# A change to a kernel

A Trainium2 kernel in raw Bass. Each change is traced through the code before it is run; then its result is given, and at the end why.

## The inputs

From the reference program:

~~~python
kernel_name = 'mk_adj_ffn_d1_adj_r2_4bbfc5'
~~~

The reference program's inputs, by name, type and shape:

~~~text
x: float32 [10000, 128]
adj: float32 [10000, 10000]
L0_gnn_item_feat: float32 [10000, 128]
L0_gnn_W_item: float32 [128, 128]
L0_gnn_b_item: float32 [128]
L0_gnn_W_user: float32 [128, 128]
L0_gnn_b_user: float32 [128]
L0_ffn_gate_w: float32 [128, 8]
L0_ffn_gate_b: float32 [8]
L0_ffn_w1: float32 [8, 128, 512]
L0_ffn_b1: float32 [8, 512]
L0_ffn_w2: float32 [8, 512, 128]
L0_ffn_b2: float32 [8, 128]
~~~

## The kernel

This version passes the check below. Parts that the changes do not touch are left out, as marked.

~~~python
from contextlib import ExitStack
import concourse.bass as bass
from concourse import mybir
ALU = mybir.AluOpType
ACT = mybir.ActivationFunctionType
AX = mybir.AxisListType
F32 = mybir.dt.float32
F32R = mybir.dt.float32r
U32 = mybir.dt.uint32
HID = 128
USERS = 10000
ITEMS = 10000
TILES = 4
TP = 125
BLOCK = TILES * TP
BLOCKS = USERS // BLOCK
FULL = ITEMS // 128
REM = ITEMS - FULL * 128
CHUNKS = FULL + 1
SIZES = [7, 6, 7, 6, 7, 6, 7, 6, 7, 6, 7, 7]
GROUPS = len(SIZES)
FIRST = [sum(SIZES[:g]) for g in range(GROUPS)]
GMAX = max(SIZES)
RAW = 3
SPLIT = 2
PER_RAW = GROUPS // RAW
HALF = GROUPS // 2
assert sum(SIZES) == CHUNKS and BLOCKS * BLOCK == USERS
EXPERTS = 8
FF = 512
FC = FF // 128
CAP = -(-5 * USERS // (4 * EXPERTS))
SLOT_P = 98
UNIT = 4 * SLOT_P
UNITS_E = -(-CAP // UNIT)
SLOTS_E = UNITS_E * UNIT
SLOTS = EXPERTS * SLOTS_E
UNITS = EXPERTS * UNITS_E
BODY = 2 * UNITS_E
REC = 132
C_GATE, C_RSTD, C_NB, C_TOK = 128, 129, 130, 131
NO_TOKEN = 16384
DROPPED = 1.0e6
EPS = 1e-5
CLIP = 1.0e4
W2 = FC * HID + FC + 1
COLS = {}
_at = 0
for _name, _n in (("ident", 128), ("tri", TP), ("rev", TILES * EXPERTS), ("tok", TILES), ("w_item", HID),
                  ("w_user", HID), ("b_item", HID), ("gate_w", EXPERTS), ("gate_b", TILES * EXPERTS),
                  ("b_user", 1)):
    COLS[_name] = (_at, _at + _n)
    _at += _n
NCONST = _at
def build(nc, adj_m, adj_r, items_t, x, consts, w1, w2, rec_d, out):
    ctx = ExitStack()
    with ctx:
        def sb(name, shape, dt=F32):
            return ctx.enter_context(nc.sbuf_tensor(name, shape, dt))
        def sem(name):
            return ctx.enter_context(nc.semaphore(name))
        cst = sb("cst", [128, NCONST])
        def const(name, rows=128):
            a, b = COLS[name]
            return cst[0:rows, a:b]
        ident = const("ident")
# ... lines 67 to 74 left out
        xb = sb("xb", [TP, TILES, HID])
        xl = sb("xl", [TP, TILES, HID])
        xlT = sb("xlT", [128, BLOCK])
        sum_a = sb("sum_a", [128, BLOCK])
        gnn = sb("gnn", [128, BLOCK])
        rec = sb("rec", [TP, TILES, REC])
        x2 = sb("x2", [TP, TILES, HID])
        x2T = sb("x2T", [128, BLOCK])
        zeros = sb("zeros", [128, 2 * REC])
# ... lines 84 to 99 left out
        exs = sb("exs", [TP, TILES])
        wmask = sb("wmask", [TP, TILES, EXPERTS])
        best = sb("best", [TP, TILES])
# ... lines 103 to 106 left out
        pos1 = sb("pos1", [TP, TILES])
        drop = sb("drop", [TP, TILES])
        slotf = sb("slotf", [TP, TILES])
        slot = sb("slot", [TP, TILES], U32)
        tok = sb("tok", [TP, TILES])
        wb1 = early[:, 0:2 * FF].rearrange("p (r n) -> p r n", r=2)
        wb2 = early[:, 2 * FF:2 * FF + 2 * W2].rearrange("p (r n) -> p r n", r=2)
        tail_at = [0]
        rawf = raw[:, :, :].rearrange("p r n -> p (r n)")
        def tail(rows, ring, *shape):
            n = 1
            for s in shape:
                n *= s
            a = tail_at[0]
            tail_at[0] += ring * n
            assert tail_at[0] <= RAW * GMAX * BLOCK
            v = rawf[0:rows, a:a + ring * n]
            if len(shape) == 1:
                return v.rearrange("p (r a) -> p r a", r=ring)
            return v.rearrange("p (r a b) -> p r a b", r=ring, a=shape[0])
        hm = tail(128, 2, FC, UNIT)
        recq = tail(SLOT_P, 4, 4, REC)
        x2q = tail(SLOT_P, 2, 4, HID)
        x2qT = tail(128, 2, UNIT)
        yT = tail(128, 2, UNIT)
        y = tail(SLOT_P, 2, 4, HID)
        ypos = tail(SLOT_P, 1, 4 * HID)
        yneg = xl[0:SLOT_P, :, :].rearrange("p j d -> p (j d)").unsqueeze(1)
        ymask = x2[0:SLOT_P, :, :].rearrange("p j d -> p (j d)").unsqueeze(1)
        yout = tail(SLOT_P, 2, 4, HID)
        toki = sb("toki", [SLOT_P, 4, 4], U32)
        bank = [ctx.enter_context(nc.psum_tensor(f"bank{i}", [128, 512], F32)) for i in range(8)]
# ... lines 139 to 142 left out
        ps_mid, ps_in, ps_y, ps_out = bank[0:4], bank[4], bank[5], bank[6]
        consts_loaded = sem("consts_loaded")
        zeros_set = sem("zeros_set")
        x1_stored = sem("x1_stored")
        scattered = sem("scattered")
        rec_free = sem("rec_free")
        set_up = sem("set_up")
# ... lines 150 to 167 left out
        x1_ready = sem("x1_ready")
# ... lines 169 to 178 left out
        slots_ready = sem("slots_ready")
        dve_chain = sem("dve_chain")
        pool_x_chain = sem("pool_x_chain")
        pool_x1_chain = sem("pool_x1_chain")
        weights_loaded = [sem(f"weights_loaded{i}") for i in range(2)]
        recq_loaded = [sem(f"recq_loaded{i}") for i in range(4)]
        x2q_ready = sem("x2q_ready")
        x2q_turned = sem("x2q_turned")
        x2qT_ready = sem("x2qT_ready")
        mid_done = sem("mid_done")
# ... lines 189 to 193 left out
        yout_ready = sem("yout_ready")
# ... lines 195 to 199 left out
            def __init__(self, eng, s, per):
                self.eng, self.s, self.per, self.n, self.base = eng, s, per, 0, 0
            def round(self, r):
                assert self.n in (0, self.per), (self.n, self.per)
                self.n, self.base = 0, r * self.per
            def did(self, ins):
                ins.then_inc(self.s, 1)
                self.n += 1
            def link(self, ins):
                self.did(ins)
                self.eng.wait_ge(self.s, self.base + self.n)
        def blocks(eng, body):
            body(0)
            with eng.Fori(1, BLOCKS) as b:
                body(b)
        def steps(eng, step):
            for k in range(BODY):
                step(0, k, k)
            with eng.Fori(1, UNITS // BODY) as i:
                for k in range(BODY):
                    step(i, k, None)
            for s in range(UNITS, UNITS + 3):
                step(s // BODY, s % BODY, s)
        def has(at, lag):
            return at is None or 0 <= at - lag < UNITS
        def group_cols(g):
            return SIZES[g] * BLOCK
        def stored_by(n):
            return n * 32 + 16
        def loads(b, g):
            extra = 1 if g % RAW == (GROUPS - 1) % RAW else 0
            return (b * (PER_RAW + extra) + g // RAW + 1 + (1 if g == GROUPS - 1 else 0)) * 16
        def wait_on_dve(dve, s, n):
            dve.wait_ge(s, n)
            nc.vector.memset(carrier_dve[:, :], 0.0)
        def wait_on_pool(pool, s, n, cell=0):
            pool.wait_ge(s, n)
            return nc.gpsimd.tensor_tensor(carrier_pool[:, cell:cell + 1], ones[:, 0:1], ones[:, 0:1], ALU.add)
        block = ctx.enter_context(nc.Block())
        @block.sync
        def _(sp):
            x_rows = x.rearrange("(r j) d -> r (j d)", j=TILES)
            out_rows = out.rearrange("(r j) d -> r (j d)", j=TILES)
            parts = ((0, 112), (112, TP))
            def load_items(g):
                if g >= 2:
                    sp.wait_ge(h_product, g - 1)
                a = FIRST[g] * 128
                b = min(a + SIZES[g] * 128, ITEMS)
                sp.dma_start(items[:, g % 2, 0:b - a], items_t[:, a:b]).then_inc(items_loaded[g % 2], 16)
            def load_x(b):
                for lo, hi in parts:
                    sp.dma_start(xb[lo:hi, :, :].rearrange("p j d -> p (j d)"),
                                 x_rows[bass.ds(b * TP + lo, hi - lo), :]).then_inc(x_loaded, 16)
            def body(b):
                first = isinstance(b, int)
                for g in range(GROUPS):
                    if first:
                        load_items(g)
                    if not first or g >= RAW:
                        sp.wait_ge(lo_ready, b * GROUPS + g - RAW + 1)
                    last = g == GROUPS - 1
                    n = (SIZES[g] - last) * BLOCK
                    a = FIRST[g] * BLOCK
                    adj_b = adj_m[b] if first else adj_m[bass.ds(b, 1), :, :].rearrange("o p n -> (o p) n")
                    sp.dma_start(raw[:, g % RAW, 0:n], adj_b[:, a:a + n],
                                 max_dma_last_dim=16384).then_inc(raw_loaded[g % RAW], 16)
                    if last:
                        rem_b = adj_r[b] if first else adj_r[bass.ds(b, 1), :, :].rearrange("o p n -> (o p) n")
                        sp.dma_start(raw[0:REM, g % RAW, n:n + BLOCK], rem_b).then_inc(raw_loaded[g % RAW], 16)
                    if first and g == 3:
                        load_x(b)
                    if first and g == GROUPS - 1:
                        sp.wait_ge(x1_stored, stored_by(0))
                    if not first and g == 6:
                        sp.wait_ge(x1_ready, b)
                        load_x(b)
                        for lo, hi in parts:
                            sp.dma_start(out_rows[bass.ds((b - 1) * TP + lo, hi - lo), :],
                                         rec[lo:hi, :, 0:HID]).then_inc(x1_stored, 16)
            sp.dma_start(cst[:, :], consts).then_inc(consts_loaded, 16)
            blocks(sp, body)
            sp.wait_ge(x1_ready, BLOCKS)
            for lo, hi in parts:
                sp.dma_start(out_rows[(BLOCKS - 1) * TP + lo:(BLOCKS - 1) * TP + hi, :],
                             rec[lo:hi, :, 0:HID]).then_inc(x1_stored, 16)
            def load_weights(e, slot_, wait):
                if wait:
                    sp.wait_ge(yT_ready, (e - 1) * UNITS_E)
                w1_e = w1[bass.ds(e, 1), :, :].rearrange("o p n -> (o p) n")
                w2_e = w2[bass.ds(e, 1), :, :].rearrange("o p n -> (o p) n")
                sp.dma_start(wb1[:, slot_, :], w1_e).then_inc(weights_loaded[slot_], 16)
                sp.dma_start(wb2[:, slot_, :], w2_e).then_inc(weights_loaded[slot_], 16)
            rec_units = rec_d.rearrange("(r j) c -> r (j c)", j=4)
            def load_rec(q, k, wait):
                if wait:
                    sp.wait_ge(yout_ready, q - 3)
                sp.dma_start(recq[:, k % 4, :, :].rearrange("p j c -> p (j c)"),
                             rec_units[bass.ds(q * SLOT_P, SLOT_P), :]).then_inc(recq_loaded[k % 4], 16)
            sp.wait_ge(h_lo_ready, GROUPS)
            load_weights(0, 0, False)
            load_weights(1, 1, False)
            sp.wait_ge(rec_free, BLOCKS + 1)
            for k in range(BODY):
                load_rec(k, k, k >= 4)
            with sp.Fori(1, UNITS // BODY) as i:
                for k in range(BODY):
                    if k % UNITS_E == 2:
                        load_weights(i * 2 + k // UNITS_E, k // UNITS_E, True)
                    load_rec(i * BODY + k, k, True)
            for k in range(2):
                sp.wait_ge(sent[k], UNITS // 2 * 64)
        @block.scalar
        def _(act):
            act.wait_ge(zeros_set, 1)
            act.dma_start(rec_d.rearrange("(p a r) c -> p a (r c)", p=128, r=2),
                          zeros[:, :].unsqueeze(1).broadcast_to([128, SLOTS // 256, 2 * REC])
                          ).then_inc(x1_stored, 16)
            act.wait_ge(consts_loaded, 16)
            def h_high(g):
                act.wait_ge(h_biased, g + 1)
                a, n = FIRST[g] * HID, SIZES[g] * HID
                m = n - HID if g == GROUPS - 1 else n
                last = nc.scalar.copy(h_hi[:, a:a + m], h_raw[:, 0:m])
                if m < n:
                    last = nc.scalar.copy(h_hi[0:REM, a + m:a + n], h_raw[0:REM, m:n])
                last.then_inc(h_hi_ready, 1)
            def high(b, g):
                act.wait_ge(raw_loaded[g % RAW], loads(b, g))
                if not isinstance(b, int) or g >= SPLIT:
                    act.wait_ge(multiplied, b * GROUPS + g - SPLIT + 1)
                m = group_cols(g)
                nc.scalar.copy(a_hi[:, g % SPLIT, 0:m], raw[:, g % RAW, 0:m]).then_inc(hi_ready, 1)
# ... lines 333 to 351 left out
            def normalize_x1(n):
                act.wait_ge(norm_ready, n + 1)
                for j in range(TILES):
                    last = nc.scalar.activation(x2[:, j, :], rec[:, j, 0:HID], ACT.Identity,
                                                scale=rec[:, j, C_RSTD:C_RSTD + 1],
                                                bias=rec[:, j, C_NB:C_NB + 1])
                last.then_inc(x2_ready, 1)
            def take_x2(n):
                act.wait_ge(x2_turned, n + 1)
                nc.scalar.copy(x2T[:, :], ps_x[:, 0:BLOCK]).then_inc(x2T_ready, 1)
            def exps(n):
                act.wait_ge(shifted, n + 1)
                nc.scalar.activation(ex[:, :, :], lgm[:, :, :], ACT.Exp).then_inc(exp_done, 1)
            def body(b):
                first = isinstance(b, int)
                for g in range(GROUPS):
                    if first:
                        h_high(g)
                    high(b, g)
                    if not first:
                        {5: normalize_x1, 7: take_x2, 10: exps}.get(g, lambda n: None)(b - 1)
                    {8: normalize_x, 9: take_a, 10: take_xl}.get(g, lambda b: None)(b)
            blocks(act, body)
            normalize_x1(BLOCKS - 1)
            take_x2(BLOCKS - 1)
            exps(BLOCKS - 1)
            def bias_of(k, lag, col):
                return wb2[:, (k - lag) // UNITS_E % 2, FC * HID + col:FC * HID + col + 1]
            def step(i, k, at):
                s = i * BODY + k
                if has(at, 0):
                    act.wait_ge(x2q_turned, s + 1)
                    if at is None or at >= 2:
                        act.wait_ge(mid_done, (s - 1) * FC)
                    nc.scalar.copy(x2qT[:, k % 2, :], ps_in[:, 0:UNIT]).then_inc(x2qT_ready, 1)
                if has(at, 1):
                    if at is None or at - 1 >= 2:
                        act.wait_ge(y_done, s - 2)
                    for f in range(FC):
                        act.wait_ge(mid_done, (s - 1) * FC + f + 1)
                        nc.scalar.activation(hm[:, (k - 1) % 2, f, :], ps_mid[f][:, 0:UNIT], ACT.Relu,
                                             bias=bias_of(k, 1, f)).then_inc(hm_ready, 1)
                if has(at, 2):
                    act.wait_ge(y_done, s - 1)
                    if at is None or at - 2 >= 2:
                        act.wait_ge(y_turned, s - 3)
                    nc.scalar.activation(yT[:, k % 2, :], ps_y[:, 0:UNIT], ACT.Identity,
                                         bias=bias_of(k, 2, FC)).then_inc(yT_ready, 1)
            steps(act, step)
        @block.vector
        def _(dve):
            v = nc.vector
            chain = Chain(dve, dve_chain, 18)
            rev = const("rev", TP).rearrange("p (j e) -> p j e", j=TILES)
            gate_b = const("gate_b", TP).rearrange("p (j e) -> p j e", j=TILES)
            def each(t):
                return t[:, :].unsqueeze(2).broadcast_to([TP, TILES, EXPERTS])
            def h_bias(g):
                dve.wait_ge(h_product, g + 1)
                if g >= 1:
                    dve.wait_ge(h_lo_ready, g)
                n = SIZES[g]
                m = n - 1 if g == GROUPS - 1 else n
                for c0, c1 in ((0, 4), (4, m)):
                    last = v.tensor_tensor(
                        h_raw[:, c0 * HID:c1 * HID].rearrange("p (c d) -> p c d", d=HID),
                        ps_h[c0 // 4][:, 0:(c1 - c0) * HID].rearrange("p (c d) -> p c d", d=HID),
                        const("b_item").unsqueeze(1).broadcast_to([128, c1 - c0, HID]), ALU.add)
                if m < n:
                    last = v.tensor_tensor(h_raw[0:REM, m * HID:n * HID],
                                           ps_h[1][0:REM, (m - 4) * HID:(n - 4) * HID],
                                           const("b_item", REM), ALU.add)
                last.then_inc(h_biased, 1)
            def h_low(g):
                dve.wait_ge(h_hi_ready, g + 1)
                a, n = FIRST[g] * HID, SIZES[g] * HID
                m = n - HID if g == GROUPS - 1 else n
                last = v.tensor_tensor(h_lo[:, a:a + m], h_raw[:, 0:m], h_hi[:, a:a + m].bitcast(F32), ALU.subtract)
                if m < n:
                    last = v.tensor_tensor(h_lo[0:REM, a + m:a + n], h_raw[0:REM, m:n],
                                           h_hi[0:REM, a + m:a + n].bitcast(F32), ALU.subtract)
                last.then_inc(h_lo_ready, 1)
            def low(b, g):
                dve.wait_ge(hi_ready, b * GROUPS + g + 1)
                m = group_cols(g)
                v.tensor_tensor(a_lo[:, g % SPLIT, 0:m], raw[:, g % RAW, 0:m],
                                a_hi[:, g % SPLIT, 0:m].bitcast(F32), ALU.subtract).then_inc(lo_ready, 1)
# ... lines 439 to 445 left out
            def sum_gnn(n):
                dve.wait_ge(multiplied, (n + 1) * GROUPS)
                dve.wait_ge(a_taken, n + 1)
                v.tensor_tensor(gnn[:, :], acc_b[:, 0:BLOCK], sum_a[:, :], ALU.add).then_inc(gnn_ready, 1)
            def add_x(n):
                chain.round(n)
                dve.wait_ge(gnn_turned, n + 1)
                dve.wait_ge(x1_stored, stored_by(n))
                dve.wait_ge(rec_free, n + 1)
                v.scalar_tensor_tensor(out=rec[:, :, 0:HID],
                                       in0=ps_gnn[0:TP, :].rearrange("p (j d) -> p j d", j=TILES), scalar=0.0,
                                       in1=xb[:, :, :], op0=ALU.max, op1=ALU.add).then_inc(x1_ready, 1)
                dve.wait_ge(x1_ready, n + 1)
                for j in range(TILES):
                    last = v.bn_stats(st[:, j, :], rec[:, j, 0:HID])
                last.then_inc(stats_ready, 1)
            def choose(n):
                dve.wait_ge(logits_done, n + 1)
                chain.link(v.tensor_tensor(lg[:, :, :], ps_logit, gate_b, ALU.add))
                chain.link(v.tensor_reduce(mx[:, :], lg[:, :, :], AX.X, ALU.max))
                v.tensor_tensor(lgm[:, :, :], lg[:, :, :], each(mx), ALU.subtract).then_inc(shifted, 1)
                dve.wait_ge(shifted, n + 1)
                chain.link(v.scalar_tensor_tensor(out=wmask[:, :, :], in0=lgm[:, :, :], scalar=0.0, in1=rev,
                                                  op0=ALU.is_ge, op1=ALU.mult))
                chain.link(v.tensor_reduce(best[:, :], wmask[:, :, :], AX.X, ALU.max))
                chain.link(v.tensor_tensor(oh[:, :, :], rev, each(best), ALU.is_equal))
                chain.did(v.tensor_copy(run[:, 0, :], oh[:, 0, :]))
                chain.link(v.tensor_tensor(run[:, 1, :], oh[:, 0, :], oh[:, 1, :], ALU.add))
                chain.link(v.tensor_tensor(run[:, 2, :], run[:, 1, :], oh[:, 2, :], ALU.add))
                v.tensor_tensor(run[:, 3, :], run[:, 2, :], oh[:, 3, :], ALU.add).then_inc(run_ready, 1)
            def assign(n):
                dve.wait_ge(count_done, n + 1)
                dve.wait_ge(run_ready, n + 1)
                chain.link(v.tensor_tensor(place[:, :, :], run[:, :, :],
                                           ps_count.unsqueeze(1).broadcast_to([TP, TILES, EXPERTS]), ALU.add))
                chain.link(v.tensor_tensor(placed[:, :, :], place[:, :, :], oh[:, :, :], ALU.mult))
                chain.link(v.tensor_reduce(pos1[:, :], placed[:, :, :], AX.X, ALU.add))
                chain.did(v.tensor_scalar(drop[:, :], pos1[:, :], float(CAP), DROPPED, ALU.is_gt, ALU.mult))
                chain.did(v.scalar_tensor_tensor(out=slotf[:, :], in0=best[:, :], scalar=-float(SLOTS_E),
                                                 in1=pos1[:, :], op0=ALU.mult, op1=ALU.add))
                chain.did(v.tensor_tensor(counts[:, :], counts[:, :], run[:, 3, :], ALU.add))
                dve.wait_ge(exp_done, n + 1)
                chain.did(v.tensor_reduce(exs[:, :], ex[:, :, :], AX.X, ALU.add))
                chain.link(v.tensor_copy(rec[:, :, C_TOK:C_TOK + 1], tok[:, :].unsqueeze(2)))
                chain.did(v.reciprocal(rec[:, :, C_GATE:C_GATE + 1], exs[:, :].unsqueeze(2)))
                chain.did(v.tensor_scalar(tok[:, :], tok[:, :], float(BLOCK), None, ALU.add))
                v.scalar_tensor_tensor(out=slot[:, :], in0=slotf[:, :], scalar=float(SLOTS - 1),
                                       in1=drop[:, :], op0=ALU.add, op1=ALU.add).then_inc(slots_ready, 1)
            def body(b):
                first = isinstance(b, int)
                for g in range(GROUPS):
                    if first:
                        h_bias(g)
                        h_low(g)
                    low(b, g)
                    if not first:
                        {1: sum_gnn, 3: add_x, 9: choose, 11: assign}.get(g, lambda n: None)(b - 1)
                    if g == 6:
                        x_statistics(b)
            v.memset(zeros[:, :], 0.0).then_inc(zeros_set, 1)
            v.memset(rec[:, :, :], 0.0).then_inc(rec_free, 1)
            v.memset(ones[:, :], 1.0).then_inc(set_up, 1)
            v.memset(counts[:, :], 0.0).then_inc(set_up, 1)
            v.memset(neghalf[:, :], -0.5).then_inc(set_up, 1)
            v.memset(quarters[:, :], 0.25).then_inc(set_up, 1)
            dve.wait_ge(consts_loaded, 16)
            v.tensor_copy(tok[:, :], const("tok", TP)).then_inc(set_up, 1)
            dve.wait_ge(set_up, 5)
            blocks(dve, body)
            for stage in (sum_gnn, add_x, choose, assign):
                stage(BLOCKS - 1)
            def step(i, k, at):
                s = i * BODY + k
                if has(at, 0):
                    r = k % 4
                    dve.wait_ge(recq_loaded[r], (i * (BODY // 4) + k // 4 + 1) * 16)
                    if at is None or at >= 2:
                        dve.wait_ge(x2q_turned, s - 1)
                    for j in range(4):
                        last = v.tensor_scalar(x2q[:, k % 2, j, :], recq[:, r, j, 0:HID],
                                               recq[:, r, j, C_RSTD:C_RSTD + 1], recq[:, r, j, C_NB:C_NB + 1],
                                               ALU.mult, ALU.add)
                    last.then_inc(x2q_ready, 1)
                    if at is None or at >= 4:
                        dve.wait_ge(sent[k % 2], (i * (BODY // 2) + k // 2 - 1) * 64)
                    v.tensor_scalar(toki[:, r, :].unsqueeze(2), recq[:, r, :, C_TOK:C_TOK + 1],
                                    float(NO_TOKEN), None, ALU.add).then_inc(toki_ready, 1)
                if has(at, 3):
                    u, r = (k - 3) % 2, (k - 3) % 4
                    dve.wait_ge(y_turned, s - 2)
                    if at is None or at - 3 >= 2:
                        dve.wait_ge(yout_ready, s - 4)
                    yf = y[:, u, :, :].rearrange("p j d -> p (j d)")
                    v.tensor_tensor(y[:, u, :, :], ps_out[0:SLOT_P, :].rearrange("p (j d) -> p j d", j=4),
                                    recq[:, r, :, C_GATE:C_GATE + 1].broadcast_to([SLOT_P, 4, HID]),
                                    ALU.mult).then_inc(y_gated, 1)
                    dve.wait_ge(y_gated, s - 2)
                    v.tensor_scalar(ypos[:, 0, :], yf, 0.0, CLIP, ALU.max, ALU.min)
                    v.tensor_scalar(yneg[:, 0, :], yf, 0.0, -CLIP, ALU.min, ALU.max)
                    v.tensor_scalar(ymask[:, 0, :].bitcast(U32), yf, 0.0, 0.0, ALU.mult,
                                    ALU.not_equal).then_inc(y_parts, 1)
                    dve.wait_ge(y_parts, (s - 3) * 2 + 1)
                    v.tensor_tensor(ypos[:, 0, :], ypos[:, 0, :], yneg[:, 0, :], ALU.add).then_inc(y_parts, 1)
                    wait_on_dve(dve, y_parts, (s - 2) * 2)
                    v.copy_predicated(yf, ymask[:, 0, :].bitcast(U32), ypos[:, 0, :]).then_inc(y_ready, 1)
            steps(dve, step)
        @block.gpsimd
        def _(pool):
            p = nc.gpsimd
            def norm(sums, w, rstd, nb, chain, done):
                def cell(k):
                    return w[:, :, k:k + 1]
# ... lines 558 to 570 left out
            def norm_x(b):
                x_chain.round(b)
                if not isinstance(b, int):
                    pool.wait_ge(xl_ready, b)
                pool.wait_ge(x_stats, b + 1)
                norm(xst, xw, xrs[:, :].unsqueeze(2), xnb[:, :].unsqueeze(2), x_chain, x_norm)
            def norm_x1(n):
                x1_chain.round(n)
                pool.wait_ge(stats_ready, n + 1)
                norm(st, w, rec[:, :, C_RSTD:C_RSTD + 1], rec[:, :, C_NB:C_NB + 1], x1_chain, norm_ready)
            def scatter(n):
                wait_on_pool(pool, slots_ready, n + 1)
                for j in range(TILES):
                    p.indirect_dma_start(rec_d, bass.IndirectOffsetOnAxis(ap=slot[:, j:j + 1], axis=0),
                                         rec[:, j, :], None, bounds_check=SLOTS - 1,
                                         oob_is_err=False).then_inc(scattered, 16)
                wait_on_pool(pool, scattered, (n + 1) * (TILES * 16), 1).then_inc(rec_free, 1)
            pool.wait_ge(set_up, 5)
            norm_x(0)
            pool.wait_ge(x1_stored, stored_by(0))
            with pool.Fori(1, BLOCKS) as b:
                norm_x1(b - 1)
                norm_x(b)
                scatter(b - 1)
            norm_x1(BLOCKS - 1)
            scatter(BLOCKS - 1)
            pool.wait_ge(x1_stored, stored_by(BLOCKS))
            def step(i, k, at):
                s = i * BODY + k
                if has(at, 3):
                    u, r = (k - 3) % 2, (k - 3) % 4
                    pool.wait_ge(y_ready, s - 2)
                    if at is None or at - 3 >= 2:
                        pool.wait_ge(sent[u], (i * (BODY // 2) + (k - 3) // 2) * 64)
                    p.tensor_tensor(yout[:, u, :, :], y[:, u, :, :], recq[:, r, :, 0:HID],
                                    ALU.add).then_inc(yout_ready, 1)
                    pool.wait_ge(toki_ready, s - 2)
                    wait_on_pool(pool, yout_ready, s - 2, 2)
                    for j in range(4):
                        p.indirect_dma_start(out, bass.IndirectOffsetOnAxis(ap=toki[:, r, j:j + 1], axis=0),
                                             yout[:, u, j, :], None, bounds_check=USERS - 1,
                                             oob_is_err=False).then_inc(sent[u], 16)
            steps(pool, step)
        @block.tensor
        def _(pe):
            def h_chunks(g):
                pe.wait_ge(items_loaded[g % 2], 16 * (g // 2 + 1))
                if g >= 1:
                    pe.wait_ge(h_biased, g)
                for c in range(SIZES[g]):
                    m = REM if FIRST[g] + c == FULL else 128
                    last = nc.tensor.matmul(ps_h[c // 4][0:m, (c % 4) * HID:(c % 4 + 1) * HID],
                                            items[:, g % 2, c * 128:c * 128 + m], const("w_item"),
                                            start=True, stop=True)
                last.then_inc(h_product, 1)
# ... lines 626 to 657 left out
            def users(b):
                pe.wait_ge(xlT_ready, b + 1)
                nc.tensor.matmul(acc_b[:, 0:BLOCK], const("w_user"), xlT[:, :], start=False, stop=False)
# ... lines 661 to 678 left out
            def count(n):
                pe.wait_ge(run_ready, n + 1)
                nc.tensor.matmul(ps_count, const("tri", TP), run[:, 3, :], start=True, stop=False)
                nc.tensor.matmul(ps_count, ones[:, :], counts[:, :], start=False, stop=True).then_inc(count_done, 1)
            def body(b):
                first = isinstance(b, int)
                for g in range(GROUPS):
                    if first:
                        h_chunks(g)
                    group(b, g)
                    if not first:
                        {1: turn_gnn, 5: turn_x2, 7: logits, 9: count}.get(g, lambda n: None)(b - 1)
                    {8: turn_x, 10: users}.get(g, lambda b: None)(b)
            pe.wait_ge(consts_loaded, 16)
            pe.wait_ge(set_up, 5)
            blocks(pe, body)
            for stage in (turn_gnn, turn_x2, logits, count):
                stage(BLOCKS - 1)
            def step(i, k, at):
                s = i * BODY + k
                if has(at, 0):
                    pe.wait_ge(x2q_ready, s + 1)
                    if at is None or at >= 1:
                        pe.wait_ge(x2qT_ready, s)
                    for j in range(4):
                        last = nc.tensor.transpose(ps_in[:, j * SLOT_P:(j + 1) * SLOT_P], x2q[:, k % 2, j, :],
                                                   ident[0:SLOT_P, 0:SLOT_P])
                    last.then_inc(x2q_turned, 1)
                if has(at, 3):
                    pe.wait_ge(yT_ready, s - 2)
                    if at is None or at >= 4:
                        pe.wait_ge(y_gated, s - 3)
                    for j in range(4):
                        last = nc.tensor.transpose(ps_out[0:SLOT_P, j * HID:(j + 1) * HID],
                                                   yT[:, (k - 3) % 2, j * SLOT_P:(j + 1) * SLOT_P], ident)
                    last.then_inc(y_turned, 1)
                if has(at, 1):
                    w = (k - 1) // UNITS_E % 2
                    pe.wait_ge(weights_loaded[w], (i + (k - 1) // BODY + 1) * 32)
                    pe.wait_ge(x2qT_ready, s)
                    for f in range(FC):
                        if at is None or at >= 2:
                            pe.wait_ge(hm_ready, (s - 2) * FC + f + 1)
                        nc.tensor.matmul(ps_mid[f][:, 0:UNIT], wb1[:, w, f * 128:(f + 1) * 128],
                                         x2qT[:, (k - 1) % 2, :], start=True, stop=True).then_inc(mid_done, 1)
                if has(at, 2):
                    w = (k - 2) // UNITS_E % 2
                    pe.wait_ge(hm_ready, (s - 1) * FC)
                    if at is None or at >= 3:
                        pe.wait_ge(yT_ready, s - 2)
                    for f in range(FC):
                        last = nc.tensor.matmul(ps_y[:, 0:UNIT], wb2[:, w, f * HID:(f + 1) * HID],
                                                hm[:, (k - 2) % 2, f, :], start=(f == 0), stop=(f == FC - 1))
                    last.then_inc(y_done, 1)
            steps(pe, step)
def kernel(x, adj, L0_gnn_item_feat, L0_gnn_W_item, L0_gnn_b_item, L0_gnn_W_user, L0_gnn_b_user,
# ... lines 735 to 743 left out
    consts = np.zeros((128, NCONST), np.float32)
    def put(name, a):
        lo, hi = COLS[name]
        consts[:a.shape[0], lo:hi] = a
    q = np.arange(TP)
    put("ident", np.eye(128, dtype=np.float32))
    put("tri", (q[:, None] < q[None, :]).astype(np.float32))
    put("rev", np.tile((EXPERTS - np.arange(EXPERTS)).astype(np.float32), (TP, TILES)))
    put("tok", (q[:, None] * TILES + np.arange(TILES)[None, :] - NO_TOKEN).astype(np.float32))
    put("w_item", np.asarray(L0_gnn_W_item).T)
    put("w_user", np.asarray(L0_gnn_W_user).T)
    put("b_item", np.tile(np.asarray(L0_gnn_b_item), (128, 1)))
    put("gate_w", np.asarray(L0_ffn_gate_w))
    put("gate_b", np.tile(np.asarray(L0_ffn_gate_b), (TP, TILES)))
# ... lines 758 to 771 left out
    aps = [nc.dram_tensor(name, a.shape, mybir.dt.from_np(a.dtype), kind="ExternalInput").ap()
           for name, a in arrays.items()]
    rec_d = nc.dram_tensor("records", (SLOTS, REC), F32, kind="Internal").ap()
    out = nc.dram_tensor("out", (USERS, HID), F32, kind="ExternalOutput").ap()
# ... lines 776 to 779 left out
~~~

## The check

Each version is built for the chip and then run in the instruction-level simulator with its race detector on. The run must end, and the outputs must be finite and agree with the reference within bounds. A version can fail by a data race, a semaphore race, a deadlock, NaN or inf, wrong values, a read of memory that it has not written, or a refusal by the build. The simulator fills memory that was never written with NaN and refuses most reads of bytes that still belong to an earlier tile.

## Change 1, to the kernel above

~~~diff
--- before.py
+++ after.py
@@ -40,13 +40,13 @@
 REC = 132
 C_GATE, C_RSTD, C_NB, C_TOK = 128, 129, 130, 131
 NO_TOKEN = 16384
-DROPPED = 1.0e6
+BEYOND = 1.0e6
 EPS = 1e-5
 CLIP = 1.0e4
 W2 = FC * HID + FC + 1
 COLS = {}
 _at = 0
-for _name, _n in (("ident", 128), ("tri", TP), ("rev", TILES * EXPERTS), ("tok", TILES), ("w_item", HID),
+for _name, _n in (("ident", 128), ("tri", TP), ("rev", TILES * EXPERTS), ("tok", 2 * TILES), ("w_item", HID),
                   ("w_user", HID), ("b_item", HID), ("gate_w", EXPERTS), ("gate_b", TILES * EXPERTS),
                   ("b_user", 1)):
     COLS[_name] = (_at, _at + _n)
@@ -108,7 +108,10 @@
         drop = sb("drop", [TP, TILES])
         slotf = sb("slotf", [TP, TILES])
         slot = sb("slot", [TP, TILES], U32)
-        tok = sb("tok", [TP, TILES])
+        tok = sb("tok", [TP, 2, TILES])
+        kept_out = sb("kept_out", [TP, TILES], U32)
+        over = sb("over", [TP, TILES])
+        base = sb("base", [TP, TILES])
         wb1 = early[:, 0:2 * FF].rearrange("p (r n) -> p r n", r=2)
         wb2 = early[:, 2 * FF:2 * FF + 2 * W2].rearrange("p (r n) -> p r n", r=2)
         tail_at = [0]
@@ -125,12 +128,12 @@
                 return v.rearrange("p (r a) -> p r a", r=ring)
             return v.rearrange("p (r a b) -> p r a b", r=ring, a=shape[0])
         hm = tail(128, 2, FC, UNIT)
-        recq = tail(SLOT_P, 4, 4, REC)
+        recq = tail(SLOT_P, BODY, 4, REC)
         x2q = tail(SLOT_P, 2, 4, HID)
-        x2qT = tail(128, 2, UNIT)
-        yT = tail(128, 2, UNIT)
+        x2qT = [t[:, 0:UNIT] for t in (sum_a, gnn)]
+        yT = [t[:, 0:UNIT] for t in (x2T, xlT)]
         y = tail(SLOT_P, 2, 4, HID)
-        ypos = tail(SLOT_P, 1, 4 * HID)
+        ypos = xb[0:SLOT_P, :, :].rearrange("p j d -> p (j d)").unsqueeze(1)
         yneg = xl[0:SLOT_P, :, :].rearrange("p j d -> p (j d)").unsqueeze(1)
         ymask = x2[0:SLOT_P, :, :].rearrange("p j d -> p (j d)").unsqueeze(1)
         yout = tail(SLOT_P, 2, 4, HID)
@@ -143,7 +146,7 @@
         ps_mid, ps_in, ps_y, ps_out = bank[0:4], bank[4], bank[5], bank[6]
         consts_loaded = sem("consts_loaded")
         zeros_set = sem("zeros_set")
-        x1_stored = sem("x1_stored")
+        cleared = sem("cleared")
         scattered = sem("scattered")
         rec_free = sem("rec_free")
         set_up = sem("set_up")
@@ -181,7 +184,7 @@
         pool_x_chain = sem("pool_x_chain")
         pool_x1_chain = sem("pool_x1_chain")
         weights_loaded = [sem(f"weights_loaded{i}") for i in range(2)]
-        recq_loaded = [sem(f"recq_loaded{i}") for i in range(4)]
+        recq_loaded = [sem(f"recq_loaded{i}") for i in range(BODY)]
         x2q_ready = sem("x2q_ready")
         x2q_turned = sem("x2q_turned")
         x2qT_ready = sem("x2qT_ready")
@@ -224,8 +227,6 @@
             return at is None or 0 <= at - lag < UNITS
         def group_cols(g):
             return SIZES[g] * BLOCK
-        def stored_by(n):
-            return n * 32 + 16
         def loads(b, g):
             extra = 1 if g % RAW == (GROUPS - 1) % RAW else 0
             return (b * (PER_RAW + extra) + g // RAW + 1 + (1 if g == GROUPS - 1 else 0)) * 16
@@ -239,7 +240,6 @@
         @block.sync
         def _(sp):
             x_rows = x.rearrange("(r j) d -> r (j d)", j=TILES)
-            out_rows = out.rearrange("(r j) d -> r (j d)", j=TILES)
             parts = ((0, 112), (112, TP))
             def load_items(g):
                 if g >= 2:
@@ -254,8 +254,8 @@
             def body(b):
                 first = isinstance(b, int)
                 for g in range(GROUPS):
-                    if first:
-                        load_items(g)
+                    if first and g + 1 < GROUPS:
+                        load_items(g + 1)
                     if not first or g >= RAW:
                         sp.wait_ge(lo_ready, b * GROUPS + g - RAW + 1)
                     last = g == GROUPS - 1
@@ -269,20 +269,12 @@
                         sp.dma_start(raw[0:REM, g % RAW, n:n + BLOCK], rem_b).then_inc(raw_loaded[g % RAW], 16)
                     if first and g == 3:
                         load_x(b)
-                    if first and g == GROUPS - 1:
-                        sp.wait_ge(x1_stored, stored_by(0))
                     if not first and g == 6:
                         sp.wait_ge(x1_ready, b)
                         load_x(b)
-                        for lo, hi in parts:
-                            sp.dma_start(out_rows[bass.ds((b - 1) * TP + lo, hi - lo), :],
-                                         rec[lo:hi, :, 0:HID]).then_inc(x1_stored, 16)
             sp.dma_start(cst[:, :], consts).then_inc(consts_loaded, 16)
+            load_items(0)
             blocks(sp, body)
-            sp.wait_ge(x1_ready, BLOCKS)
-            for lo, hi in parts:
-                sp.dma_start(out_rows[(BLOCKS - 1) * TP + lo:(BLOCKS - 1) * TP + hi, :],
-                             rec[lo:hi, :, 0:HID]).then_inc(x1_stored, 16)
             def load_weights(e, slot_, wait):
                 if wait:
                     sp.wait_ge(yT_ready, (e - 1) * UNITS_E)
@@ -293,28 +285,26 @@
             rec_units = rec_d.rearrange("(r j) c -> r (j c)", j=4)
             def load_rec(q, k, wait):
                 if wait:
-                    sp.wait_ge(yout_ready, q - 3)
-                sp.dma_start(recq[:, k % 4, :, :].rearrange("p j c -> p (j c)"),
-                             rec_units[bass.ds(q * SLOT_P, SLOT_P), :]).then_inc(recq_loaded[k % 4], 16)
+                    sp.wait_ge(yout_ready, q - BODY + 1)
+                sp.dma_start(recq[:, k, :, :].rearrange("p j c -> p (j c)"),
+                             rec_units[bass.ds(q * SLOT_P, SLOT_P), :]).then_inc(recq_loaded[k], 16)
             sp.wait_ge(h_lo_ready, GROUPS)
             load_weights(0, 0, False)
             load_weights(1, 1, False)
             sp.wait_ge(rec_free, BLOCKS + 1)
             for k in range(BODY):
-                load_rec(k, k, k >= 4)
+                load_rec(k, k, False)
             with sp.Fori(1, UNITS // BODY) as i:
                 for k in range(BODY):
                     if k % UNITS_E == 2:
                         load_weights(i * 2 + k // UNITS_E, k // UNITS_E, True)
                     load_rec(i * BODY + k, k, True)
+            sp.wait_ge(scattered, BLOCKS * TILES * 32)
             for k in range(2):
                 sp.wait_ge(sent[k], UNITS // 2 * 64)
         @block.scalar
         def _(act):
             act.wait_ge(zeros_set, 1)
-            act.dma_start(rec_d.rearrange("(p a r) c -> p a (r c)", p=128, r=2),
-                          zeros[:, :].unsqueeze(1).broadcast_to([128, SLOTS // 256, 2 * REC])
-                          ).then_inc(x1_stored, 16)
             act.wait_ge(consts_loaded, 16)
             def h_high(g):
                 act.wait_ge(h_biased, g + 1)
@@ -365,12 +355,17 @@
             def body(b):
                 first = isinstance(b, int)
                 for g in range(GROUPS):
-                    if first:
-                        h_high(g)
                     high(b, g)
+                    if first and g + 1 < GROUPS:
+                        h_high(g + 1)
+                    if first and g == 3:
+                        act.dma_start(rec_d.rearrange("(p a r) c -> p a (r c)", p=128, r=2),
+                                      zeros[:, :].unsqueeze(1).broadcast_to([128, SLOTS // 256, 2 * REC])
+                                      ).then_inc(cleared, 16)
                     if not first:
                         {5: normalize_x1, 7: take_x2, 10: exps}.get(g, lambda n: None)(b - 1)
                     {8: normalize_x, 9: take_a, 10: take_xl}.get(g, lambda b: None)(b)
+            h_high(0)
             blocks(act, body)
             normalize_x1(BLOCKS - 1)
             take_x2(BLOCKS - 1)
@@ -383,7 +378,7 @@
                     act.wait_ge(x2q_turned, s + 1)
                     if at is None or at >= 2:
                         act.wait_ge(mid_done, (s - 1) * FC)
-                    nc.scalar.copy(x2qT[:, k % 2, :], ps_in[:, 0:UNIT]).then_inc(x2qT_ready, 1)
+                    nc.scalar.copy(x2qT[k % 2], ps_in[:, 0:UNIT]).then_inc(x2qT_ready, 1)
                 if has(at, 1):
                     if at is None or at - 1 >= 2:
                         act.wait_ge(y_done, s - 2)
@@ -395,13 +390,13 @@
                     act.wait_ge(y_done, s - 1)
                     if at is None or at - 2 >= 2:
                         act.wait_ge(y_turned, s - 3)
-                    nc.scalar.activation(yT[:, k % 2, :], ps_y[:, 0:UNIT], ACT.Identity,
+                    nc.scalar.activation(yT[k % 2], ps_y[:, 0:UNIT], ACT.Identity,
                                          bias=bias_of(k, 2, FC)).then_inc(yT_ready, 1)
             steps(act, step)
         @block.vector
         def _(dve):
             v = nc.vector
-            chain = Chain(dve, dve_chain, 18)
+            chain = Chain(dve, dve_chain, 21)
             rev = const("rev", TP).rearrange("p (j e) -> p j e", j=TILES)
             gate_b = const("gate_b", TP).rearrange("p (j e) -> p j e", j=TILES)
             def each(t):
@@ -450,7 +445,6 @@
             def add_x(n):
                 chain.round(n)
                 dve.wait_ge(gnn_turned, n + 1)
-                dve.wait_ge(x1_stored, stored_by(n))
                 dve.wait_ge(rec_free, n + 1)
                 v.scalar_tensor_tensor(out=rec[:, :, 0:HID],
                                        in0=ps_gnn[0:TP, :].rearrange("p (j d) -> p j d", j=TILES), scalar=0.0,
@@ -480,24 +474,30 @@
                                            ps_count.unsqueeze(1).broadcast_to([TP, TILES, EXPERTS]), ALU.add))
                 chain.link(v.tensor_tensor(placed[:, :, :], place[:, :, :], oh[:, :, :], ALU.mult))
                 chain.link(v.tensor_reduce(pos1[:, :], placed[:, :, :], AX.X, ALU.add))
-                chain.did(v.tensor_scalar(drop[:, :], pos1[:, :], float(CAP), DROPPED, ALU.is_gt, ALU.mult))
-                chain.did(v.scalar_tensor_tensor(out=slotf[:, :], in0=best[:, :], scalar=-float(SLOTS_E),
-                                                 in1=pos1[:, :], op0=ALU.mult, op1=ALU.add))
+                chain.did(v.tensor_scalar(over[:, :], pos1[:, :], float(CAP), None, ALU.is_gt))
+                chain.did(v.tensor_scalar(base[:, :], best[:, :], -float(SLOTS_E), float(SLOTS - 1),
+                                          ALU.mult, ALU.add))
                 chain.did(v.tensor_tensor(counts[:, :], counts[:, :], run[:, 3, :], ALU.add))
                 dve.wait_ge(exp_done, n + 1)
                 chain.did(v.tensor_reduce(exs[:, :], ex[:, :, :], AX.X, ALU.add))
-                chain.link(v.tensor_copy(rec[:, :, C_TOK:C_TOK + 1], tok[:, :].unsqueeze(2)))
-                chain.did(v.reciprocal(rec[:, :, C_GATE:C_GATE + 1], exs[:, :].unsqueeze(2)))
-                chain.did(v.tensor_scalar(tok[:, :], tok[:, :], float(BLOCK), None, ALU.add))
-                v.scalar_tensor_tensor(out=slot[:, :], in0=slotf[:, :], scalar=float(SLOTS - 1),
-                                       in1=drop[:, :], op0=ALU.add, op1=ALU.add).then_inc(slots_ready, 1)
+                chain.link(v.tensor_copy(rec[:, :, C_TOK:C_TOK + 1], tok[:, 0, :].unsqueeze(2)))
+                chain.did(v.scalar_tensor_tensor(out=drop[:, :], in0=pos1[:, :], scalar=0.5, in1=over[:, :],
+                                                 op0=ALU.is_lt, op1=ALU.max))
+                chain.did(v.tensor_tensor(slotf[:, :], base[:, :], pos1[:, :], ALU.add))
+                chain.link(v.reciprocal(rec[:, :, C_GATE:C_GATE + 1], exs[:, :].unsqueeze(2)))
+                chain.did(v.scalar_tensor_tensor(out=kept_out[:, :], in0=drop[:, :], scalar=-BEYOND,
+                                                 in1=tok[:, 1, :], op0=ALU.mult, op1=ALU.add))
+                v.scalar_tensor_tensor(out=slot[:, :], in0=drop[:, :], scalar=BEYOND,
+                                       in1=slotf[:, :], op0=ALU.mult, op1=ALU.add).then_inc(slots_ready, 1)
+                chain.link(v.tensor_scalar(tok[:, :, :], tok[:, :, :], float(BLOCK), None, ALU.add))
             def body(b):
                 first = isinstance(b, int)
                 for g in range(GROUPS):
-                    if first:
-                        h_bias(g)
-                        h_low(g)
+                    if first and g + 1 < GROUPS:
+                        h_bias(g + 1)
                     low(b, g)
+                    if first and g + 1 < GROUPS:
+                        h_low(g + 1)
                     if not first:
                         {1: sum_gnn, 3: add_x, 9: choose, 11: assign}.get(g, lambda n: None)(b - 1)
                     if g == 6:
@@ -509,29 +509,30 @@
             v.memset(neghalf[:, :], -0.5).then_inc(set_up, 1)
             v.memset(quarters[:, :], 0.25).then_inc(set_up, 1)
             dve.wait_ge(consts_loaded, 16)
-            v.tensor_copy(tok[:, :], const("tok", TP)).then_inc(set_up, 1)
+            v.tensor_copy(tok[:, :, :].rearrange("p a j -> p (a j)"), const("tok", TP)).then_inc(set_up, 1)
             dve.wait_ge(set_up, 5)
+            h_bias(0)
+            h_low(0)
             blocks(dve, body)
             for stage in (sum_gnn, add_x, choose, assign):
                 stage(BLOCKS - 1)
             def step(i, k, at):
                 s = i * BODY + k
                 if has(at, 0):
-                    r = k % 4
-                    dve.wait_ge(recq_loaded[r], (i * (BODY // 4) + k // 4 + 1) * 16)
+                    dve.wait_ge(recq_loaded[k], (i + 1) * 16)
                     if at is None or at >= 2:
                         dve.wait_ge(x2q_turned, s - 1)
                     for j in range(4):
-                        last = v.tensor_scalar(x2q[:, k % 2, j, :], recq[:, r, j, 0:HID],
-                                               recq[:, r, j, C_RSTD:C_RSTD + 1], recq[:, r, j, C_NB:C_NB + 1],
+                        last = v.tensor_scalar(x2q[:, k % 2, j, :], recq[:, k, j, 0:HID],
+                                               recq[:, k, j, C_RSTD:C_RSTD + 1], recq[:, k, j, C_NB:C_NB + 1],
                                                ALU.mult, ALU.add)
                     last.then_inc(x2q_ready, 1)
                     if at is None or at >= 4:
                         dve.wait_ge(sent[k % 2], (i * (BODY // 2) + k // 2 - 1) * 64)
-                    v.tensor_scalar(toki[:, r, :].unsqueeze(2), recq[:, r, :, C_TOK:C_TOK + 1],
+                    v.tensor_scalar(toki[:, k % 4, :].unsqueeze(2), recq[:, k, :, C_TOK:C_TOK + 1],
                                     float(NO_TOKEN), None, ALU.add).then_inc(toki_ready, 1)
                 if has(at, 3):
-                    u, r = (k - 3) % 2, (k - 3) % 4
+                    u, r = (k - 3) % 2, (k - 3) % BODY
                     dve.wait_ge(y_turned, s - 2)
                     if at is None or at - 3 >= 2:
                         dve.wait_ge(yout_ready, s - 4)
@@ -584,21 +585,23 @@
                     p.indirect_dma_start(rec_d, bass.IndirectOffsetOnAxis(ap=slot[:, j:j + 1], axis=0),
                                          rec[:, j, :], None, bounds_check=SLOTS - 1,
                                          oob_is_err=False).then_inc(scattered, 16)
-                wait_on_pool(pool, scattered, (n + 1) * (TILES * 16), 1).then_inc(rec_free, 1)
+                    p.indirect_dma_start(out, bass.IndirectOffsetOnAxis(ap=kept_out[:, j:j + 1], axis=0),
+                                         rec[:, j, 0:HID], None, bounds_check=USERS - 1,
+                                         oob_is_err=False).then_inc(scattered, 16)
+                wait_on_pool(pool, scattered, (n + 1) * (TILES * 32), 1).then_inc(rec_free, 1)
             pool.wait_ge(set_up, 5)
             norm_x(0)
-            pool.wait_ge(x1_stored, stored_by(0))
+            pool.wait_ge(cleared, 16)
             with pool.Fori(1, BLOCKS) as b:
                 norm_x1(b - 1)
                 norm_x(b)
                 scatter(b - 1)
             norm_x1(BLOCKS - 1)
             scatter(BLOCKS - 1)
-            pool.wait_ge(x1_stored, stored_by(BLOCKS))
             def step(i, k, at):
                 s = i * BODY + k
                 if has(at, 3):
-                    u, r = (k - 3) % 2, (k - 3) % 4
+                    u, r = (k - 3) % 2, (k - 3) % BODY
                     pool.wait_ge(y_ready, s - 2)
                     if at is None or at - 3 >= 2:
                         pool.wait_ge(sent[u], (i * (BODY // 2) + (k - 3) // 2) * 64)
@@ -607,7 +610,7 @@
                     pool.wait_ge(toki_ready, s - 2)
                     wait_on_pool(pool, yout_ready, s - 2, 2)
                     for j in range(4):
-                        p.indirect_dma_start(out, bass.IndirectOffsetOnAxis(ap=toki[:, r, j:j + 1], axis=0),
+                        p.indirect_dma_start(out, bass.IndirectOffsetOnAxis(ap=toki[:, (k - 3) % 4, j:j + 1], axis=0),
                                              yout[:, u, j, :], None, bounds_check=USERS - 1,
                                              oob_is_err=False).then_inc(sent[u], 16)
             steps(pool, step)
@@ -683,14 +686,15 @@
             def body(b):
                 first = isinstance(b, int)
                 for g in range(GROUPS):
-                    if first:
-                        h_chunks(g)
+                    if first and g + 1 < GROUPS:
+                        h_chunks(g + 1)
                     group(b, g)
                     if not first:
                         {1: turn_gnn, 5: turn_x2, 7: logits, 9: count}.get(g, lambda n: None)(b - 1)
                     {8: turn_x, 10: users}.get(g, lambda b: None)(b)
             pe.wait_ge(consts_loaded, 16)
             pe.wait_ge(set_up, 5)
+            h_chunks(0)
             blocks(pe, body)
             for stage in (turn_gnn, turn_x2, logits, count):
                 stage(BLOCKS - 1)
@@ -710,7 +714,7 @@
                         pe.wait_ge(y_gated, s - 3)
                     for j in range(4):
                         last = nc.tensor.transpose(ps_out[0:SLOT_P, j * HID:(j + 1) * HID],
-                                                   yT[:, (k - 3) % 2, j * SLOT_P:(j + 1) * SLOT_P], ident)
+                                                   yT[(k - 3) % 2][:, j * SLOT_P:(j + 1) * SLOT_P], ident)
                     last.then_inc(y_turned, 1)
                 if has(at, 1):
                     w = (k - 1) // UNITS_E % 2
@@ -720,7 +724,7 @@
                         if at is None or at >= 2:
                             pe.wait_ge(hm_ready, (s - 2) * FC + f + 1)
                         nc.tensor.matmul(ps_mid[f][:, 0:UNIT], wb1[:, w, f * 128:(f + 1) * 128],
-                                         x2qT[:, (k - 1) % 2, :], start=True, stop=True).then_inc(mid_done, 1)
+                                         x2qT[(k - 1) % 2], start=True, stop=True).then_inc(mid_done, 1)
                 if has(at, 2):
                     w = (k - 2) // UNITS_E % 2
                     pe.wait_ge(hm_ready, (s - 1) * FC)
@@ -749,7 +753,8 @@
     put("ident", np.eye(128, dtype=np.float32))
     put("tri", (q[:, None] < q[None, :]).astype(np.float32))
     put("rev", np.tile((EXPERTS - np.arange(EXPERTS)).astype(np.float32), (TP, TILES)))
-    put("tok", (q[:, None] * TILES + np.arange(TILES)[None, :] - NO_TOKEN).astype(np.float32))
+    tok = q[:, None] * TILES + np.arange(TILES)[None, :]
+    put("tok", np.concatenate([tok - NO_TOKEN, tok + BEYOND], axis=1).astype(np.float32))
     put("w_item", np.asarray(L0_gnn_W_item).T)
     put("w_user", np.asarray(L0_gnn_W_user).T)
     put("b_item", np.tile(np.asarray(L0_gnn_b_item), (128, 1)))
~~~

### Trace

1. Hunks in order.
- Constants: `DROPPED` becomes `BEYOND`; the `tok` const widens from 4 to 8 columns.
- Tiles: `tok` is [TP, 2, TILES]; `kept_out`, `over`, `base` are new.
- Tail: `recq` ring goes from 4 to 8; `x2qT` moves to `sum_a`/`gnn`, `yT` to `x2T`/`xlT`, `ypos` to `xb`.
- Semaphores: `x1_stored` goes, `cleared` comes, `recq_loaded` becomes eight; `stored_by` and `out_rows` go.
- SP: items load one group ahead, direct stores to `out` go, `load_rec` waits `q - BODY + 1`, a final `scattered` wait is added.
- ACT: the clear of `rec_d` moves to g == 3; `h_high` runs one ahead; list indexing for `x2qT`/`yT`.
- DVE: chain 18 to 21, one wait leaves `add_x`, `assign` is rewritten, `h_bias`/`h_low` are shifted, `recq` indexed by k.
- Pool: `scatter` gains four indirect DMAs to `out`; two waits change; `toki` is indexed `(k - 3) % 4`.
- PE: `h_chunks` runs one ahead. Host: `tok` gets two halves.

2. Numbers: CAP 1563, UNIT 392, UNITS_E 4, SLOTS_E 1568, SLOTS 12544, UNITS 32, BODY 8. Tail columns: hm 3136, recq 8*528 = 4224, x2q 1024, y 1024, yout 1024, total 10432 against 3*7*500 = 10500. The assertion holds.

3. SBUF space. Growth is `tok` 16, three tiles of 16 and `cst` 16, so 80 bytes before padding. Several sizes are in omitted lines, so a total cannot be formed. Nothing printed shows that 80 bytes overflow.

4. Does the shifted h pipeline deadlock? Group 0: SP `load_items(0)`; PE `h_chunks(0)`; DVE `h_bias(0)`; ACT `h_high(0)`; DVE `h_low(0)`. None needs a block loop. In trip g, PE `h_chunks(g+1)` needs `h_biased` g+1, met by `h_bias(g)` in the previous trip. DVE `h_bias(g+1)` needs `h_product` g+2 and `h_lo_ready` g+1, both available. `low(g)` needs ACT `high(g)`, issued before `h_high(g+1)`. `high(g)` needs `multiplied` g-1, that is PE group g-2. `h_low(g+1)` needs `h_hi_ready` g+2, which follows `high(g)`. At g = 10 the last h group is made; at g = 11 the guards skip. SP `load_items(g+1)` waits `h_product` >= g, so group g-1, the previous owner of that `items` slot, is consumed. No cycle. `group` and the PSUM alias lines are left out.

5. Is `h_raw` overwritten early? `h_bias(g+1)` waits `h_lo_ready` g+1, and `h_low(g)` itself waited `h_hi_ready` g+1, so both readers are done. `load_weights` still follows `h_lo_ready` 12.

6. The moved clear. `zeros` is guarded by `zeros_set`; Pool waits `cleared` 16 before its Fori, hence before every scatter. Does ACT reach g = 3 without Pool's later work? `norm_x(0)` precedes that wait, and block-0 stages after g = 3 use only it as far as printed. SP reads `rec_d` after `rec_free` 21, which inherits the order. Closed.

7. Chain count: `choose` gives 8 increments. `assign`: place 9, placed 10, pos1 11, over 12, base 13, counts 14, exs 15, token copy 16, drop 17, slotf 18, reciprocal 19, kept_out 20, tok 21. It equals 21, so round n starts at 21n.

8. Read-after-write in `assign`. `drop` reads `over` (12), and `slotf` reads `base` (13); the link at 16 waits for both. `kept_out` and `slot` read `drop` (17) and `slotf` (18); the link at 19 waits for both. The reciprocal reads `exs` (15), waited at 16.

9. Can the `tok` update overwrite bytes `kept_out` still reads? Its neighbours are `kept_out`, `slot`, then the update, with no wait between. This is write-after-read on one queue. The Trainium skill's VectorE page describes strict order with the pipe drained before the next op starts; its warning concerns stale reads after writes, not this direction. The page also says an unheld op may start earlier, but `slot` lies between as well. No failure follows. The next round's reads come after the link at 21.

10. Does Pool see `kept_out`? `slots_ready` sits on `slot`, the instruction after it on the same in-order queue, so its completion covers the earlier op. Pool also runs a carrier op after the wait.

11. Values. `best` = 8 - e, so `base` = -(8-e)*1568 + 12543 and `slotf` = e*1568 + pos - 1. Kept: drop 0, slot in range (pos at most 1563), `kept_out` = token + 1e6, beyond 9999 and skipped. Dropped: slot above 12543 and skipped, `kept_out` = token exactly, since all numbers lie below 2^24. In block 19 the token reaches 9999. Each row of `out` is written once: dropped ones with x1, kept ones by the tail. Empty slots hold zero, giving 16384, out of bounds. The result equals the old store-then-overwrite.

12. Waits that left with the direct stores. `add_x(n)` waits `rec_free` n+1. Pool raises that after `scattered` reaches n*128 for the earlier blocks: eight DMAs of 16 per block make 128, matching `TILES * 32`. All readers of `rec` by DMA are included, as are `slot` and `kept_out`. SP's end value 20*128 = 2560 is the full total. Full counts only are awaited. Scatter to `out` also finishes before the expert stage writes there.

13. Moved tiles. `sum_a` is last read by DVE `sum_gnn(19)`, `gnn` by PE `turn_gnn(19)`. ACT writes them after `x2q_turned`, which follows `x2q_ready` from DVE's tail and later PE work. `x2T` and `xlT` are written as `yT` after `y_done`, later than PE's `logits` and `users`. `xb` is last read by ACT's normalization and DVE `add_x(19)`, both before DVE's tail through the x2 chain. Its 98 rows of 512 columns are fully written before `ypos` is read. Each [128, 392] view fits 500 columns.

14. `recq` ring. First loads k = 0..7 overwrite `raw` after `rec_free` 21, which implies every `low` and `high` finished. Reload of q = 8 waits `yout_ready` 1, unit 0's last reader; q = 31 waits 24, unit 23's. DVE waits `recq_loaded[k]` (i+1)*16: 16, then 32, up to 64. At k = 0 the lagged slot is 5, holding unit s-3. `toki` stays at s % 4.

15. Weights: i = 1, k = 2 waits `yT_ready` 4 with units up to 9 already requested; k = 6 waits 8 with units 0 to 7 loaded. No deadlock arises.

16. Weighing: no fault was found. The riskiest access is the read of `tok[:, 1, :]` by `kept_out` ahead of the in-place update, closed by VectorE's order; next is the `rec` reuse, closed by the 128-step `scattered` wait. The omitted PSUM alias and size lines leave some doubt. The forecast is a pass.

Verdict before the run: it passes the check (chance of passing: 86 in 100).

### Result

The version failed with a data race.

~~~text
RaceCondition: Single-core race (core 0)
WRITE(tok) without proper synchronization with prior op READ(tok) which is DVE instruction #105, but this WRITE is only synchronized with DVE instructions through #104.
Prior Instruction I-1180 : DVE TensorScalarPtr wait:S[dve_chain]>=R[DVE_tmp_1177] out=[dt.uint32@kept_out_set:[[4, 125], [1, 4]]] in=[dt.float32@drop_set:[[4, 125], [1, 4]], -1000000, dt.float32@tok_set+4:[[8, 125], [1, 4]]] op0=AluOpType.mult reverse0=False op1=AluOpType.add reverse1=False apply_transpose=False is_tensor_scalar_addr=False is_scalar_tensor_tensor=True is_tensor_tensor_scan=False negate_second_output=False  update:S[dve_chain]++1
Current Instruction I-1182 : DVE TensorScalarPtr out=[dt.float32@tok_set:[[8, 125], [1, 8]]] in=[dt.float32@tok_set:[[8, 125], [1, 8]], 500] op0=AluOpType.add reverse0=False op1=AluOpType.bypass reverse1=False apply_transpose=False is_tensor_scalar_addr=False is_scalar_tensor_tensor=False is_tensor_tensor_scan=False negate_second_output=False  update:S[dve_chain]++1
~~~

## Trying a fix

The message names I-1182, the in-place `tok` update, writing [1, 8] per partition, and I-1180, the `kept_out` op (#105), reading [1, 4] at `tok_set+4`, which is `tok[:, 1, :]`. The write is synchronized only through #104. In `assign` the last `chain.link` before the update is on the reciprocal, increment 19; `kept_out` is increment 20 under `chain.did`, and `slot` adds no wait. Step 9 took queue order for enough. The change added this reader and moved the update behind it. A repair can wait for count 20 before the update: linking `kept_out` does that and keeps the count at 21. Earlier `tok[:, 0, :]` is read by increment 16, already linked. `over`, `base` and `exs` are read by increment 19, linked; `drop` and `slotf` are reused only after `slots_ready` and `rec_free`.

~~~diff
--- before.py
+++ after.py
@@ -486,6 +486,6 @@
                 chain.did(v.tensor_tensor(slotf[:, :], base[:, :], pos1[:, :], ALU.add))
                 chain.link(v.reciprocal(rec[:, :, C_GATE:C_GATE + 1], exs[:, :].unsqueeze(2)))
-                chain.did(v.scalar_tensor_tensor(out=kept_out[:, :], in0=drop[:, :], scalar=-BEYOND,
-                                                 in1=tok[:, 1, :], op0=ALU.mult, op1=ALU.add))
+                chain.link(v.scalar_tensor_tensor(out=kept_out[:, :], in0=drop[:, :], scalar=-BEYOND,
+                                                  in1=tok[:, 1, :], op0=ALU.mult, op1=ALU.add))
                 v.scalar_tensor_tensor(out=slot[:, :], in0=drop[:, :], scalar=BEYOND,
                                        in1=slotf[:, :], op0=ALU.mult, op1=ALU.add).then_inc(slots_ready, 1)
~~~

The vector queue now waits for `dve_chain` at 21n + 20 before `slot` and the update, so the read of `tok[:, 1, :]` has completed. The awaited increment comes from an op already issued on that queue, so no deadlock arises, and neither the total of 21 nor any memory size changes. The remaining risk is a second fault in the expert stage, where `xb`, `sum_a`, `gnn`, `x2T` and `xlT` are reused and some earlier readers are left out. Chance of passing: 88 in 100.

The patched version passed the check.

The run confirms the cause: with `kept_out` linked, the check passes; the patched version was not run on a chip. The patch cures the fault and undoes nothing of the change. It gives up one overlap: `slot` now also waits for `kept_out`, whose output it does not read. An untested alternative is a wait for chain count 20 between `slot` and the `tok` update.

## Why change 1 failed

The deciding rule comes from the message: an overwrite on the same VectorE queue needs a wait or an explicit drain that covers the earlier read; queue order and the op in between do not count. The old kernel's only reader of `tok` in `assign` besides the update itself was the `C_TOK` copy, whose `chain.link` waited first. Harm on a chip is unclear: neither version was run on one.

The trace in hindsight. Step 9 went wrong. It found the exact pair, then closed it by VectorE order and a drained pipe. It leaned on the drain although the VectorE page calls that a start-to-start gap and adds that an op not held starts earlier; step 9 named that caveat and set it aside because of `slot`.

The printed code showed the rule. `Chain.link` exists to wait on the engine's own increments, and `h_bias` waits for DVE's own `h_lo_ready` before it overwrites the `h_raw` that `h_low` read. Step 5 rested on that very wait. Step 7's own count already numbered the reader and the last link before it, so comparing the two would have shown the gap.

Step 16 repeated the error by calling the pair closed. Recounted, the tail sum of 10432, the 80 bytes and the chain total of 21 are right. Step 10's reliance on `slots_ready` alone to cover `kept_out` is not tested by the patched version, where `slot` is issued only after the wait for `kept_out`. The starting kernel, which passes, covers the reciprocal's write to `rec` for Pool in the same way, by `slots_ready` on a later instruction of the queue.

To carry over. When a new reader of a buffer is added ahead of an overwrite of it on the same VectorE queue, check that an explicit drain stands between them or that a wait before the overwrite covers the increment of the reader or of a later compute instruction on that queue. Under this checker, an intervening op or the pipeline drain does not replace that wait.
